# A change to a kernel

A Trainium2 kernel in raw Bass. Each change is traced through the code before it is run; then its result is given, and at the end why.

## The inputs

From the reference program:

~~~python
kernel_name = 'mk_xattn_ffn_d1_seqx_r4_b57ee9'
~~~

The reference program's inputs, by name, type and shape:

~~~text
x: float32 [32, 256, 256]
ctx_1024: float32 [32, 256, 256]
fside_Bx1xSxS2_0: float32 [32, 1, 256, 256]
L0_xattn_Wq: float32 [1024, 256]
L0_xattn_Wk: float32 [1024, 256]
L0_xattn_Wv: float32 [1024, 256]
L0_xattn_Wo: float32 [256, 1024]
L0_ffn_input_ids: int32 [2, 128]
L0_ffn_gate_w: float32 [16, 256]
L0_ffn_gate_b: float32 [16]
L0_ffn_w13: float32 [16, 256, 256]
L0_ffn_w2: float32 [16, 256, 128]
L0_ffn_w13_s: float32 [256, 256]
L0_ffn_w2_s: float32 [256, 128]
~~~

## The kernel

This version passes the check below. Parts that the changes do not touch are left out, as marked.

~~~python
from contextlib import ExitStack
import concourse.bass as bass
from concourse import mybir
F32 = mybir.dt.float32
F32R = mybir.dt.float32r
U32 = mybir.dt.uint32
I32 = mybir.dt.int32
BF16 = mybir.dt.bfloat16
ALU = mybir.AluOpType
ACT = mybir.ActivationFunctionType
AXX = mybir.AxisListType.X
P = 128
EPS = 1e-5
TOPK = 4
ROUTE_SCALE = 2.5
BIG = 3.0e38
DMA = 16
# ... lines 18 to 24 left out
GROUP_START = [sum(GROUP_BATCHES[:g]) for g in range(GROUPS + 1)]
EARLY = GROUP_START[-1] - 1
SET_BATCHES = 2
SET_TILES = SET_BATCHES * BATCH_TILES
SETS = GROUP_START[-1] // SET_BATCHES
GROUP_SETS = [n // SET_BATCHES for n in GROUP_BATCHES]
FIRST_SET = [start // SET_BATCHES for start in GROUP_START]
# ... lines 32 to 59 left out
    def tile(self, n):
        return self.tiles[n % self.size]
# ... lines 62 to 71 left out
class Shared:
    def __init__(self, ctx, nc, B, S, D, n_exp):
# ... lines 74 to 90 left out
        self.s_xnout = [sem(f"s_xnout{i}") for i in range(2)]
# ... lines 92 to 118 left out
        self.router = Router(ctx, nc, self)
# ... lines 120 to 133 left out
    def cleared_here(self, eng, s):
        eng.wait_ge(self.s_zero[s % 2], DMA * sum(self.clears_of(n) for n in range(s % 2, s + 1, 2)))
    def scattered_here(self, eng, b):
        g = sum(b >= start for start in GROUP_START[1:GROUPS])
        turns = (b - GROUP_START[g]) // 2 + 1
        eng.wait_ge(self.s_scat[g][b % 2], BATCH_TILES * TOPK * DMA * turns)
class Router:
    LEAD = N_EXPERTS // 2
    def __init__(self, ctx, nc, shared):
# ... lines 143 to 146 left out
        self.shared = shared
# ... lines 148 to 150 left out
        self.topf = sb("topf", [P, SET_TILES, TOPK])
        self.onehot = [sb(f"onehot{n}", [P, SET_TILES, TOPK, N_EXPERTS], BF16) for n in range(2)]
        self.mask = sb("mask", [P, SET_TILES + 1, N_EXPERTS], BF16)
        self.halves = sb("halves", [P, SET_TILES, 2, N_EXPERTS], BF16)
        self.prod = sb("prod", [P, SET_TILES, TOPK, N_EXPERTS])
        self.taken = sb("taken", [P, SET_TILES, TOPK])
# ... lines 157 to 164 left out
        self.found = sb("found", [P, SET_TILES, TOPK, N_EXPERTS])
        self.spot = [sb(f"spot{n}", [P, SET_TILES * TOPK]) for n in range(4)]
# ... lines 167 to 180 left out
    def choose(self, dve, s, k):
# ... lines 182 to 201 left out
        elif k == 7:
            self.chain.done(dve.tensor_copy(self.topf[:, :, :], self.topi[:, :, 0:TOPK]))
        elif k == 8:
            if s >= 2:
                dve.wait_ge(self.s_slot, s - 1)
            self.chain.done(dve.tensor_tensor(
                onehot, self.shared.iota[:, :].unsqueeze(1).unsqueeze(1).broadcast_to([P, SET_TILES, TOPK, N_EXPERTS]),
                self.topf[:, :, :].unsqueeze(3).broadcast_to([P, SET_TILES, TOPK, N_EXPERTS]), ALU.is_equal))
# ... lines 210 to 214 left out
        elif k == 11:
            self.chain.done(dve.tensor_tensor(self.prod[:, :, :, :], onehot,
                                              sc[:, :, :].unsqueeze(2).broadcast_to([P, SET_TILES, TOPK, N_EXPERTS]), ALU.mult))
# ... lines 218 to 223 left out
        else:
            dve.scalar_tensor_tensor(self.shared.weight[:, SET_TILES * s:SET_TILES * (s + 1), :], self.taken[:, :, :], ROUTE_SCALE,
                                     self.wrec[:, :].unsqueeze(2).broadcast_to([P, SET_TILES, TOPK]), ALU.mult,
                                     ALU.mult).then_inc(self.s_weight, 1)
# ... lines 228 to 244 left out
    PLACE_STEPS = 23
    def place(self, eng, chain, s, k):
        opens = s in FIRST_SET
# ... lines 248 to 257 left out
        if k == 0:
            if not opens:
                chain.done(eng.tensor_tensor(self.over[:, :], count, room, ALU.subtract))
        elif k == 1:
            chain.done(eng.tensor_scalar(self.over[:, :], count if opens else self.over[:, :], P / 2 - 0.5, ROUND_TO_TILE, ALU.add, ALU.add))
        elif k == 2:
            chain.done(eng.tensor_scalar(need, self.over[:, :], ROUND_TO_TILE, float(P) if opens else 0.0, ALU.subtract, ALU.max))
# ... lines 265 to 277 left out
        elif k == 8:
            chain.done(eng.tensor_tensor(fresh, ends, need if opens else self.used[:, :], ALU.subtract))
        elif k == 9:
            if not opens:
                chain.done(eng.tensor_tensor(gap, following, fresh, ALU.subtract))
                chain.done(eng.tensor_tensor(within, for_tiles(room), rank, ALU.subtract))
        elif k == 10:
            chain.done(eng.tensor_tensor(rank, rank, for_tiles(fresh), ALU.add))
            chain.done(eng.tensor_tensor(room, need if opens else self.used[:, :], count, ALU.subtract))
            if not opens:
                chain.done(eng.tensor_scalar(within, within, 0.0, 1.0, ALU.max, ALU.min))
                chain.done(eng.tensor_scalar(kept, need, 1.0, 1.0, ALU.min, ALU.subtract))
        elif k == 11:
            chain.done(eng.tensor_tensor(following, fresh, count, ALU.add))
            if not opens:
                chain.done(eng.tensor_tensor(within, within, for_tiles(gap), ALU.mult))
                chain.done(eng.tensor_tensor(kept, kept, gap, ALU.mult))
        elif k == 12:
            if not opens:
                chain.done(eng.tensor_tensor(rank, rank, within, ALU.add))
                chain.done(eng.tensor_tensor(following, following, kept, ALU.subtract))
        elif k == 13:
            chain.done(eng.tensor_tensor(found[:, :, :, :], self.onehot[s % 2][:, :, :, :],
                                         rank.unsqueeze(2).broadcast_to([P, SET_TILES, TOPK, N_EXPERTS]), ALU.mult))
# ... lines 302 to 304 left out
        elif k == 17:
            chain.done(eng.tensor_tensor(spot.rearrange("p (t j) -> p t j", j=TOPK), found[:, :, :, 0], found[:, :, :, 1], ALU.add))
        elif k == 18:
            chain.done(eng.tensor_scalar(tile, spot, 0.5 - P / 2, ROUND_DOWN_TILE, ALU.add, ALU.add))
            chain.done(eng.tensor_scalar(quad, spot, 0.5 - QUAD_TILES * P / 2, ROUND_DOWN_QUAD, ALU.add, ALU.add))
            chain.done(eng.tensor_scalar(four, spot, float(QUAD_TILES), None, ALU.mult))
        elif k == 19:
            chain.done(eng.tensor_scalar(tile, tile, ROUND_DOWN_TILE, 1.0 / P - QUAD_TILES, ALU.subtract, ALU.mult))
            chain.done(eng.tensor_scalar(quad, quad, ROUND_DOWN_QUAD, 1.0 - 1.0 / P, ALU.subtract, ALU.mult))
# ... lines 314 to 320 left out
    def tabulate(self, dve, g):
        ends = self.ends[:, FIRST_SET[g]:FIRST_SET[g + 1], :].rearrange("p s e -> p (s e)")
# ... lines 323 to 325 left out
        dve.wait_ge(self.s_slot, FIRST_SET[g + 1])
        for q in range(TABLE_COLUMNS[g]):
# ... lines 328 to 334 left out
            self.chain.done(dve.tensor_scalar(back, turn, ROUND_DOWN_EXPERTS, -1.0, ALU.subtract, ALU.mult))
            self.chain.here(dve)
            at = sum(TABLE_COLUMNS[:g]) + q
# ... lines 338 to 342 left out
    shared.attention_operands = operands
def emit_attention(nc, shared, block, ident_dram, gate_wT, gate_b, iota, x, ctxT, mask, wqT, wkT, wvT, woT, x2, w13_sT, w2_sT, w13T, w2T):
    B, S, D = x.shape
    INNER = wqT.shape[1]
    DH = 64
    H = INNER // DH
    NT = S // P
    NK = D // P
    NP = H // 2
    NE = INNER // P
    G = B * H
# ... lines 354 to 391 stand in the diff
    FIRST_CLEAR = 3
    with ExitStack() as ctx:
        def sb(name, shape, dt=F32):
            return ctx.enter_context(nc.sbuf_tensor(name, shape, dt))
        def sem(name):
            return ctx.enter_context(nc.semaphore(name))
        def pair_of(name, shape):
            return sb(name + "_hi", shape, F32R), sb(name + "_lo", shape, F32R)
        assert INNER == ATTENTION_WIDTH
        wq, wk = shared.wqk[0:2], shared.wqk[2:4]
# ... lines 402 to 422 left out
        x_in = Ring(x_tile, sem, "x_in", 4, [P, NT, D], F32)
        c_in = Ring(sb, sem, "c_in", 2, [P, NK, S], F32)
        m_in = Ring(sb, sem, "m_in", 2, [P, NT, S], F32)
        s_x2out = shared.s_rows_out
        assert len(s_x2out) == x_in.size
        xn = shared.rows.tile(2)
        xnT = [pair_of(f"xnT{i}", [P, NK, S]) for i in range(2)]
        cT = [pair_of(f"cT{i}", [P, NK, S]) for i in range(2)]
        V = sb("V", [P, NT, NP, 4, DH], F32R)
        att = pair_of("att", [P, NE, S])
        att_sum = [sb(f"att_sum{i}", [P, S]) for i in range(2)]
        K_HI, Q_HI, K_LO, Q_LO = range(4)
# ... lines 435 to 439 left out
        PT = [pair_of(f"PT{i}", [P, NT, S]) for i in range(PT_RING)]
        ways = shared.rows.tiles[:2] + x_in.tiles[2:0:-1] + E + [c_in.tiles[1], m_in.tiles[1]]
        left_by = {11: 0, 12: 1, 13: 2, 14: 11, 15: 12}
        ways += [ways[first] for first in (0, 1, 2, 0, 1)]
        assert len(ways) == W_O and W_V == 12
# ... lines 445 to 455 left out
        xn2 = shared.rows.tiles[:2]
# ... lines 457 to 462 left out
        assert COPIES == SET_TILES
        st62, mv2 = sb("st62", [P, NT, 6]), sb("mv2", [P, NT, 2])
        veps2, rstd2 = sb("veps2", [P, NT]), sb("rstd2", [P, NT])
        s_bn2, s_agg2, s_veps2, s_rstd2, s_xn2 = (sem(n) for n in ("s_bn2", "s_agg2", "s_veps2", "s_rstd2", "s_xn2"))
# ... lines 467 to 474 left out
        assert len(s_stage) == W_O
        s_const = sem("s_const")
        s_pj, s_hi, s_pjfree = sem("s_pj"), sem("s_hi"), sem("s_pjfree")
# ... lines 478 to 481 left out
        s_chi, s_clo = sem("s_chi"), sem("s_clo")
        uses, number = {}, {}
        def use(step, what):
            number[what] = len(number)
            uses.setdefault(step, []).append(what)
# ... lines 487 to 489 left out
        for g in range(G - H + WO_STEPS[-1] + 1):
            b, h = divmod(g, H)
            if g < G and g // 2 + QK_LEAD < G // 2:
                use(g, ("kq"[g % 2], g // 2 + QK_LEAD))
            for part, at in enumerate(WO_STEPS):
                n, late = divmod(g - at, H)
                if late == 0 and 0 <= n < B:
                    use(g, ("wo", n, part))
            if h == XT_STEP and b + 1 < B:
                use(g, ("xT", b + 1))
            if h == RT_STEP and 0 <= b - 2 < EARLY:
                use(g, ("rT", b - 2))
            ends = b - 2 == EARLY - 1
            if 0 <= b - 2 < EARLY and h == LG_STEP - (END_STEPS if ends else 0):
                use(g, ("lg", b - 2))
            if 0 <= b - 2 < EARLY and h == LT_STEP - (END_STEPS - 1 if ends else 0) and ((b - 2) % SET_BATCHES == SET_BATCHES - 1 or ends):
                use(g, ("lt", (b - 2) // SET_BATCHES))
            if g in RANKS_AT:
                use(g, ("rk", RANKS_AT.index(g)))
            for part, at in enumerate(V_STEPS):
                n, late = divmod(g - at, H)
                if late == 0 and n < B and (n or at >= 0):
# ... lines 512 to 520 left out
            for i in range(K_HERE[0], Q_HERE[0]):
                weight(i)
            for what in first[1:]:
                part(what)
            for i in range(Q_HERE[0], V_HERE[0]):
                weight(i)
        WO_LAST = 2 * NT - 1
        assert len(V_STEPS) == 2 * NT == len(WO_STEPS)
        def qk_buf(pair):
            return pair % QK_RING
        def half(a):
            return slice(a * DH, (a + 1) * DH)
        def stacked_here(eng, pair, a):
            eng.wait_ge(s_qkst[pair % 2][a], 2 * DMA * (pair // 2 + 1))
        shared.finished = [(s_pj, len(number)), (shared.s_warm, 1), (router.s_weight, SETS - 1), (s_attlo, G // 2)]
        @block.sync
        def _(sp):
            def load_x(n):
                if n < B:
                    if n >= x_in.size:
                        sp.wait_ge(s_x2out[n % x_in.size], DMA * (n // x_in.size))
                        sp.wait_ge(s_xn2, NT * (min(n - x_in.size, EARLY - 1) + 1))
                    sp.dma_start(x_in.tile(n)[:, :, :], x[n].rearrange("(p t) d -> p t d", p=P)).then_inc(x_in.sem(n), DMA)
            def load_context(n):
                if n < B:
                    if n >= c_in.size:
                        sp.wait_ge(s_clo, n - c_in.size + 1)
                    elif n:
                        sp.wait_ge(s_wlo, ways.index(c_in.tile(n)) + 1)
                    sp.dma_start(c_in.tile(n)[:, :, :], ctxT[n].rearrange("(p k) s -> p k s", p=P)).then_inc(c_in.sem(n), DMA)
            def load_mask(n):
                if n < B:
                    if n >= 2:
                        sp.wait_ge(s_max, H * (n - 1))
                    elif n:
                        sp.wait_ge(s_wlo, ways.index(m_in.tile(n)) + 1)
# ... lines 557 to 565 left out
            def stack(pair):
                src, to = qk_sp[qk_buf(pair)], qk_st[pair % 2]
                sp.wait_ge(s_pjfree, number[("q", pair)] + 1)
# ... lines 569 to 576 left out
            def store(b):
                sp.wait_ge(s_pjfree, number[("wo", b, WO_LAST)] + 1)
                sp.dma_start(x2[b].rearrange("(p t) d -> p t d", p=P), x_in.tile(b)[:, :, :]).then_inc(
                    s_x2out[b % x_in.size], DMA)
# ... lines 581 to 588 left out
            def store_normed(b):
                sp.wait_ge(s_xn2, NT * (b + 1))
                sp.dma_start(shared.xn_rows[b].rearrange("(p t) d -> p t d", p=P), xn2[b % 2][:, :, :]).then_inc(
                    shared.s_xnout[b % 2], DMA)
            def load_normed(b):
                sp.wait_ge(shared.s_xnout[b % 2], DMA * (b // 2 + 1))
# ... lines 595 to 607 left out
            sp.wait_ge(s_wlo, ways.index(x_in.tile(1)) + 1)
# ... lines 609 to 614 left out
            for g in steps:
                b, h = divmod(g, H)
# ... lines 617 to 626 left out
                if h == XN_OUT_STEP and 0 <= b - 2 < EARLY:
# ... lines 628 to 630 left out
                if g == SHARED_STEP - 6:
                    sp.wait_ge(s_clo, B)
                    for m, source in ((0, w13_sT.rearrange("(k p) n -> p k n", p=P)), (1, w2_sT)):
                        to = c_in.tiles[m][:, 0, :] if m else c_in.tiles[m][:, :, :]
                        sp.dma_start(to, source).then_inc(shared.s_sw, DMA)
                    sp.wait_ge(s_pj, number[("xT", B - 1)] + 1)
                    sp.dma_start(xn[:, :, :], shared.xn_rows[0].rearrange("(p t) d -> p t d", p=P)).then_inc(shared.s_first_rows[0], DMA)
                    for n in range(2):
                        kept = B - x_in.size + n
                        sp.wait_ge(s_x2out[n], DMA * (kept // x_in.size + 1))
                        sp.wait_ge(s_xn2, NT * (kept + 1))
                        sp.dma_start(x_in.tile(n)[:, :, :], shared.xn_rows[n + 1].rearrange("(p t) d -> p t d", p=P)).then_inc(
                            shared.s_first_rows[n + 1], DMA)
                if g == WEIGHTS_STEP - 4:
                    sp.wait_ge(s_pj, number[("v", B - 1, 2 * NT - 1)] + 1)
                    for n in range(2):
                        shared.load_weights(sp, n, w13T, w2T)
                if 0 <= g - WEIGHTS_STEP < 4:
                    sp.wait_ge(s_pj, number[("q", B * NP - 1)] + 1)
                    for n in range(2 * (g - WEIGHTS_STEP) + 2, 2 * (g - WEIGHTS_STEP) + 4):
                        shared.load_weights(sp, n, w13T, w2T)
                if h == CM_STEP:
                    load_context(b + 1)
                    load_mask(b + 1)
                if h == WO_STEPS[-1] - H and b:
# ... lines 656 to 658 left out
        def _(pool):
# ... lines 660 to 664 left out
            pool.wait_ge(s_qkz, 4)
            pool.memset(shared.ones[:, :], 1.0).then_inc(s_ones, 1)
            pool.wait_ge(s_ones, 1)
            pool.iota(rowcol[:, :], [[1, P]], base=0, channel_multiplier=-1,
                      allow_small_or_imprecise_dtypes=True).then_inc(s_iota, 1)
            pool.iota(shared.tile_at[:, :], [[P * P, max(TABLE_COLUMNS)]], base=0, channel_multiplier=P,
                      allow_small_or_imprecise_dtypes=True).then_inc(s_iota, 1)
            router.clear_leads(pool)
            pool.wait_ge(router.s_lead, router.LEADS)
            def split_context(b):
# ... lines 675 to 682 stand in the diff
                pool.wait_ge(s_atthi, pair + 1)
                j = pair % NP
                pool.tensor_tensor(att[1][:, j, :], att_sum[pair % 2][:, :], f32(att[0][:, j, :]), ALU.subtract).then_inc(s_attlo, 1)
            def inverse_std(b):
                pool.wait_ge(s_agg, b + 1)
                pool.tensor_scalar(veps[:, :], mv[:, :, 1], EPS, None, ALU.add).then_inc(s_veps, 1)
                pool.wait_ge(s_veps, b + 1)
                pool.tensor_tensor(rstd[:, :], veps[:, :], mhalf[:, :], ALU.pow).then_inc(s_rstd, 1)
            def inverse_std2(b):
                pool.wait_ge(s_agg2, b + 1)
# ... lines 693 to 706 stand in the diff
                    if b % SET_BATCHES == 0:
                        pool.wait_ge(router.s_slot, b // SET_BATCHES + 1)
                        shared.cleared_here(pool, b // SET_BATCHES)
                    sv.wait(pool, b)
                pool.indirect_dma_start(
                    out=shared.sorted_rows[g], out_offset=bass.IndirectOffsetOnAxis(ap=shared.slot[:, b * NT + t, j:j + 1], axis=0),
# ... lines 713 to 718 stand in the diff
                    i = wo_weight(g)
                    hi, lo = chunks[i][1]
                    pool.wait_ge(s_whi, i + 1)
                    pool.tensor_tensor(lo, staged(i), f32(hi), ALU.subtract).then_inc(s_olo, 1)
                n = g - SUM_LAG
                if n >= 0 and n % 2:
                    att_lo(n // 2)
                pool.wait_ge(s_exp, g + 1)
                pool.wait_ge(s_rinv, g + 1)
                e, r = E[g % E_RING], g % E_RING
# ... lines 729 to 742 stand in the diff
                    router.place(pool, router.placing, s, k)
                if g in scatter_at:
                    scatter(*scatter_at[g])
            for pair in range((G - SUM_LAG) // 2, G // 2):
                att_lo(pair)
        @block.tensor
        def _(pe):
            def bank(what):
                n = number[what]
                if n >= 2:
                    pe.wait_ge(s_pjfree, n - 1)
                return pj[n % 2]
            def fill(what):
# ... lines 756 to 763 left out
                elif kind == "rT":
                    pe.wait_ge(s_xn2, NT * (n + 1))
                    for t in range(NT):
                        for k in range(NK):
                            last = pe.transpose(ps[:, k * S + t * P:k * S + (t + 1) * P],
                                                xn2[n % 2][:, t, k * P:(k + 1) * P], ident[:, :])
                elif kind == "lg":
                    if n == 0:
                        pe.wait_ge(s_gatelo, 1)
                    pe.wait_ge(s_pjfree, number[("rT", n)] + 1)
# ... lines 774 to 777 left out
                elif kind == "lt":
                    pe.wait_ge(s_pjfree, number[("lg", min((n + 1) * SET_BATCHES, EARLY) - 1)] + 1)
                    last = pe.transpose(ps[:, 0:P], lgT[:, :], ident[:, :])
                elif kind == "rk":
                    last = router.ranks(pe, n, ps)
                elif kind == "v":
# ... lines 784 to 787 left out
                    for k in range(NK):
                        last = split_products(
                            pe, ps[:, :], [c[:, k, t * P:(t + 1) * P] for c in cT[n % 2]],
                            [w[:, k, half_at * 512:(half_at + 1) * 512] for w in wv], k == 0, k == NK - 1)
                elif kind == "q":
# ... lines 793 to 795 left out
                    pe.wait_ge(s_pjfree, number[("xT", b)] + 1)
# ... lines 797 to 800 left out
                elif kind == "k":
# ... lines 802 to 805 left out
                    for k in range(NK):
                        last = split_products(
                            pe, ps[:, 0:S], [w[:, k, j * P:(j + 1) * P] for w in wk],
                            [c[:, k, :] for c in cT[b % 2]], k == 0, k == NK - 1)
# ... lines 810 to 818 left out
                last.then_inc(s_pj, 1)
# ... lines 820 to 839 left out
            def values(g):
                pair, a = divmod(g, 2)
                b, j = divmod(pair, NP)
                pe.wait_ge(s_ptlo, g + 1)
                if a == 0 and j % (NP // 2) == 0:
                    pe.wait_ge(s_pjfree, number[("v", b, NT - 1 if j == 0 else 2 * NT - 1)] + 1)
                if g >= 2:
                    pe.wait_ge(s_sum, g - 1)
                for k in range(NT):
                    for part in range(2):
                        last = pe.matmul(pV[g % 2][:, 0:S], V[:, k, j, 2 * a:2 * a + 2, :],
                                         PT[g % PT_RING][part][:, k, :], start=k + part == 0, stop=k == NT - 1 and part == 1)
                last.then_inc(s_PV, 1)
# ... lines 853 to 855 left out
            for g in steps:
# ... lines 857 to 865 left out
                if 0 <= g - PV_LAG < G:
                    values(g - PV_LAG)
# ... lines 868 to 870 left out
        def _(act):
# ... lines 872 to 874 left out
            def hi_part(what):
# ... lines 876 to 878 left out
                act.wait_ge(s_pj, number[what] + 1)
                ps = pj[number[what] % 2]
                if kind == "xT":
                    if n >= 2:
                        act.wait_ge(s_pj, number[("q", (n - 1) * NP - 1)] + 1)
                    last = act.activation(xnT[n % 2][0][:, :, :], ps[:, :].rearrange("p (k s) -> p k s", k=NK), ACT.Copy)
                elif kind == "rT":
                    if n:
                        act.wait_ge(s_pj, number[("lg", n - 1)] + 1)
                    last = act.activation(xrT[0][:, :, :], ps[:, :].rearrange("p (k s) -> p k s", k=NK), ACT.Copy)
                elif kind == "v":
                    half_at, t = divmod(what[2], NT)
                    if n and t == 0:
                        act.wait_ge(s_PV, (n - 1) * H + (half_at + 1) * H // 2)
# ... lines 893 to 901 left out
            for g in steps:
# ... lines 903 to 934 left out
                if 0 <= n < G and n % 2:
# ... lines 936 to 938 left out
                    if b and j % (NP // 2) == 0:
                        act.wait_ge(s_pj, number[("wo", b - 1, NT - 1 if j == 0 else WO_LAST)] + 1)
                    act.activation(att[0][:, j, :], att_sum[pair % 2][:, :], ACT.Copy).then_inc(s_atthi, 1)
                if g == H:
# ... lines 943 to 945 left out
                if g == SHARED_STEP:
                    act.wait_ge(s_pj, number[("v", B - 1, 2 * NT - 1)] + 1)
                    act.wait_ge(shared.s_sw, 2 * DMA)
                    act.activation(shared.sw13[0][:, :, 0:2 * EXPERT_WIDTH], c_in.tiles[0][:, :, :], ACT.Copy)
                    act.activation(shared.sw13[0][:, :, 2 * EXPERT_WIDTH:], shared.gate[:, :, :], ACT.Copy)
                    act.activation(shared.sw2[0], c_in.tiles[1][:, 0, :], ACT.Copy).then_inc(shared.s_swhi, 1)
                if g in SET_FROM:
                    t = SET_FROM.index(g)
                    act.wait_ge(s_pjfree, number[("lt", t)] + 1)
                    router.exponentials(act, t)
            act.activation(shared.warm[:, :], shared.gate_b[:, 0:1], ACT.Silu).then_inc(shared.s_warm, 1)
        @block.vector
        def _(dve):
            his = [0]
            def statistics(b, t):
                if t == 0:
                    x_in.wait(dve, b)
                dve.bn_stats(st6[:, t, :], x_in.tile(b)[:, t, :]).then_inc(s_bn, 1)
# ... lines 964 to 968 left out
            def apply_norm(b, t):
                if t == 0:
                    dve.wait_ge(s_rstd, b + 1)
                    if b:
                        dve.wait_ge(s_pj, number[("xT", b - 1)] + 1)
                dve.tensor_scalar(xn[:, t, :], x_in.tile(b)[:, t, :], mv[:, t, 0:1], rstd[:, t:t + 1],
                                  ALU.subtract, ALU.mult).then_inc(s_xn, 1)
            def statistics2(b, t):
                dve.wait_ge(s_pjfree, number[("wo", b, NT + t)] + 1)
                if b and t == 0:
                    dve.wait_ge(s_xn2, NT * b)
                dve.bn_stats(st62[:, t, :], x_in.tile(b)[:, t, :]).then_inc(s_bn2, 1)
# ... lines 981 to 985 left out
            def lo_part(what):
                kind, n = what[0], what[1]
                ps = pj[number[what] % 2]
                if kind == "lg":
                    dve.wait_ge(s_pj, number[what] + 1)
                    turn, at = divmod(n, SET_BATCHES)
                    if at == 0 and turn:
                        dve.wait_ge(s_pj, number[("lt", turn - 1)] + 1)
# ... lines 994 to 996 left out
                    last.then_inc(s_pjfree, 1)
                    return
                if kind == "lt":
                    dve.wait_ge(s_pj, number[what] + 1)
                    tiles = min(SET_BATCHES, EARLY - n * SET_BATCHES) * NT
                    dve.reduce_sum(router.sc[n % 2][:, 0:tiles, :],
                                   ps[:, 0:tiles * 2 * N_EXPERTS].rearrange("p (t i e) -> p t e i", t=tiles, i=2), AXX).then_inc(s_pjfree, 1)
                    return
                if kind == "rk":
                    dve.wait_ge(s_pj, number[what] + 1)
                    router.keep_ranks(dve, n, ps).then_inc(s_pjfree, 1)
                    return
                if kind == "wo":
                    dve.wait_ge(s_pj, number[what] + 1)
                    half_at, t = divmod(what[2], NT)
                    if half_at:
                        dve.wait_ge(s_pjfree, number[("wo", n, t)] + 1)
                    xt = x_in.tile(n)[:, t, :]
                    last = dve.tensor_tensor(xt, ps[:, 0:D], xt, ALU.add)
                    last.then_inc(s_pjfree, 1)
# ... lines 1017 to 1019 left out
                if kind == "rT":
                    hi, lo = xrT
                    last = dve.tensor_tensor(lo[:, :, :], ps[:, :].rearrange("p (k s) -> p k s", k=NK), f32(hi[:, :, :]), ALU.subtract)
                elif kind == "xT":
                    hi, lo = xnT[n % 2]
                    last = dve.tensor_tensor(lo[:, :, :], ps[:, :].rearrange("p (k s) -> p k s", k=NK), f32(hi[:, :, :]), ALU.subtract)
                elif kind == "v":
                    half_at, t = divmod(what[2], NT)
                    j = half_at * NP // 2
                    hi, lo = (V[:, t, j:j + NP // 2, at, :] for at in (slice(0, 4, 3), slice(1, 3)))
                    last = dve.tensor_tensor(lo, ps[:, :].rearrange("p (j a d) -> p j a d", a=2, d=DH), f32(hi), ALU.subtract)
                else:
                    plain = qk_sp[qk_buf(n)]
                    hi, lo = (K_HI, K_LO) if kind == "k" else (Q_HI, Q_LO)
                    last = dve.tensor_tensor(plain[:, lo, :], ps[:, 0:S], f32(plain[:, hi, :]), ALU.subtract)
                last.then_inc(s_pjfree, 1)
# ... lines 1036 to 1041 left out
            def weight_lo(i):
                hi, lo = chunks[i][1]
                dve.wait_ge(s_whi, i + 1)
                dve.tensor_tensor(lo, staged(i), f32(hi), ALU.subtract).then_inc(s_wlo, 1)
# ... lines 1046 to 1051 left out
            for g in steps:
                b, h = divmod(g, H)
                if 0 <= g < G:
                    r = g % E_RING
                    dve.wait_ge(s_S, g + 1)
                    if g < E_RING:
                        dve.wait_ge(s_wlo, ways.index(E[g]) + 1)
# ... lines 1059 to 1078 left out
                if 0 <= g - T_LAG < G:
                    n = g - T_LAG
                    dve.wait_ge(s_pthi, n + 1)
                    hi, lo = PT[n % PT_RING]
                    dve.tensor_tensor(lo[:, :, :], pT[n % 2][:, :, :], f32(hi[:, :, :]), ALU.subtract).then_inc(s_ptlo, 1)
# ... lines 1084 to 1108 left out
                if g == SHARED_STEP + 1:
# ... lines 1110 to 1112 left out
                    dve.tensor_tensor(shared.sw2[1], c_in.tiles[1][:, 0, :], f32(shared.sw2[0]), ALU.subtract).then_inc(shared.s_swlo, 1)
# ... lines 1114 to 1124 left out
def emit_experts(nc, shared, block, x2, w13T, w2T, out):
    B, S, D = x2.shape
    N_EXP = w13T.shape[0]
    INTER = w2T.shape[1]
    NT, NK = S // P, D // P
    H1 = 2 * INTER
    LAST = B - 1
    router = shared.router
# ... lines 1133 to 1139 left out
    waiting = [b for b in range(B) if b not in PARKED]
    for g in range(GROUPS):
        for k in range(PAIRS_OF[g]):
            units.append(("sorted", g, k))
            while len(waiting) > ENDING and first_c[g] + k + 1 >= sorted_before(waiting[0] // SET_BATCHES) + 4 * (waiting[0] % SET_BATCHES) + 2:
                units.append(("dense", waiting.pop(0)))
# ... lines 1146 to 1156 left out
    LATE_RANKS = {SETS - 2: 0, SETS - 1: CHOOSE_AT + 9}
    LATE_PLACES, POOL_PLACES = 3, 2
    LATE_STEPS = -(-router.PLACE_STEPS // LATE_PLACES)
    POOL_STEPS = -(-router.PLACE_STEPS // POOL_PLACES)
    TABLE_AT = LATE_RANKS[SETS - 1] + LATE_STEPS + 1
    scattered = shared.scattered_before
    BATCH_STEPS, SCATTER_FROM = 4, 10
    scatter_at, fetch_at, at = {}, {}, SCATTER_FROM
# ... lines 1165 to 1184 left out
    for n, step in enumerate(gather_of):
# ... lines 1186 to 1227 left out
    with ExitStack() as ctx:
# ... lines 1229 to 1264 left out
        NXT, NGA = len(xT), len(gate_act)
        hT = [pair_of(f"ehT{n}", [P, NT, P]) for n in range(2)] + [shared.hidden_third]
        NHT = len(hT)
# ... lines 1268 to 1301 left out
        def turned(i):
            return sum(is_sorted(n) for n in range(i))
# ... lines 1304 to 1339 left out
        def _(sp):
# ... lines 1341 to 1347 left out
            def xn_stored(b):
                sp.wait_ge(shared.s_xnout[b % 2], DMA * (b // 2 + 1))
            def load_dense(b):
                m = before_last.index(b)
                if m >= NLN:
                    sp.wait_ge(s_T, worked(at_dense[before_last[m - NLN]]) + 1)
                if m == READY:
                    xn_stored(EARLY - 1 - (EARLY - 1) % 2)
                sp.wait_ge(shared.s_xnout[b % 2], DMA * (b // 2 + 1))
                sp.dma_start(x_ln[m % NLN][:, :, :], rows_of(shared.xn_rows[b])).then_inc(s_xln[m % NLN], DMA)
            def load_acc(use):
# ... lines 1359 to 1362 left out
                if acc_of[use] == NACC - 1 and acc_turn[use] == 0:
                    xn_stored(EARLY - 1 - EARLY % 2)
# ... lines 1365 to 1397 left out
            def load_to_scatter(b):
# ... lines 1399 to 1401 left out
                sp.wait_ge(shared.s_xnout[b % 2], DMA * (b // 2 + 1))
                sp.dma_start(to_scatter[n % 2][:, :, :], rows_of(shared.xn_rows[b])).then_inc(s_toscat[n % 2], DMA)
            def spread_experts(g):
                sp.wait_ge(router.s_ended, g + 1)
                for q in range(TABLE_COLUMNS[g]):
                    n, at = min(P, 2 * PAIRS_OF[g] - q * P), 2 * first_c[g] + q * P
                    column = sum(TABLE_COLUMNS[:g]) + q
                    sp.dma_start(expert_of[0:1, at:at + n], shared.ended[0:n, column:column + 1]).then_inc(s_et[g], DMA)
            attention_done(sp)
            for i in STEPS:
                if is_a("dense", i + 5) and not is_last(i + 5) and before_last.index(units[i + 5][1]) >= READY:
# ... lines 1413 to 1418 left out
                if i == TABLE_AT + 1:
# ... lines 1420 to 1433 left out
        def _(pool):
# ... lines 1435 to 1440 left out
            def split_second(e):
# ... lines 1442 to 1444 left out
                pool.tensor_tensor(split2(e, 1), shared.raw_weights(e)[1], f32(split2(e, 0)), ALU.subtract).then_inc(s_w2lo, 1)
# ... lines 1446 to 1448 left out
            def scatter(b, t, j):
                g = sum(b >= start for start in GROUP_START[1:GROUPS])
                n = b - scattered
                if t + j == 0:
                    if b % SET_BATCHES == 0:
                        pool.wait_ge(router.s_slot, b // SET_BATCHES + 1)
                        shared.cleared_here(pool, b // SET_BATCHES)
# ... lines 1456 to 1479 left out
            for i in STEPS:
# ... lines 1481 to 1485 left out
                if 0 <= at < POOL_STEPS:
                    if at == 0:
                        pool.wait_ge(s_placed, 1)
                    for k in range(POOL_PLACES * at, min(POOL_PLACES * (at + 1), router.PLACE_STEPS)):
                        router.place(pool, router.placing, SETS - 2, k)
                if i in scatter_at or i in gathers_at:
                    keep_pace(i)
                for b, t, j in scatter_at.get(i, ()):
# ... lines 1494 to 1497 left out
        def _(pe):
            def transposed(i):
# ... lines 1500 to 1502 left out
                    rows = xn_last
                elif u[0] == "dense":
                    m = before_last.index(u[1])
                    pe.wait_ge(s_xln[m % NLN], DMA * (m // NLN + 1))
                    rows = x_ln[m % NLN]
                else:
                    c = sorted_number(i)
                    q = c // 2
                    pe.wait_ge(s_xg[q % NXG], DMA * (q // NXG + 1))
                    rows = xg[q % NXG][:, quad_tiles(c), :]
                w = worked(i)
                if w >= 2:
                    pe.wait_ge(s_xlo, w - 1)
                for t in range(NT):
                    for k in range(NK):
                        last = pe.transpose(pT[w % 2][:, k, t * P:(t + 1) * P], rows[:, t, k * P:(k + 1) * P], shared.ident[:, :])
                last.then_inc(s_T, 1)
            experts = {}
            def gate_up(i):
                u, w = units[i], worked(i)
                pe.wait_ge(s_xlo, w + 1)
                if w >= 2:
                    pe.wait_ge(s_hid, w - 1)
                if u[0] == "dense":
                    if i == 0:
                        pe.wait_ge(shared.s_swlo, 1)
# ... lines 1529 to 1539 left out
                else:
# ... lines 1541 to 1545 left out
                    if k2 % 2 == 0:
                        _, values = nc.values_load_multi_w_load_instructions(
                            expert_of[0:1, 2 * (first_c[g] + k2):2 * (first_c[g] + k2) + 4], engines=[pe.engine], min_val=0, max_val=N_EXP - 1,
                            skip_runtime_bounds_check_because="held below the number of experts")
                        for n2 in range(4):
                            experts[g, 2 * k2 + n2] = values[n2]
# ... lines 1552 to 1568 left out
            def down(i):
# ... lines 1570 to 1572 left out
                done_d, done_s = (sum(is_a(kind, n) for n in earlier) for kind in ("dense", "sorted"))
# ... lines 1574 to 1587 left out
            for i in STEPS:
# ... lines 1589 to 1596 left out
                for s, at in LATE_RANKS.items():
                    if i == at:
                        router.ranks(pe, s, pR).then_inc(s_rank, 1)
        @block.scalar
        def _(act):
            ATTENTION_INPUT_FROM = 6
            def weight_hi(e):
                shared.weights_here(act, e)
                if e == ATTENTION_INPUT_FROM:
                    for n in range(4):
                        act.wait_ge(shared.s_rows_out[n], DMA * (B // 4))
# ... lines 1608 to 1622 left out
            def keep_logits(i):
                w = worked(i)
                act.wait_ge(s_GU, w + 1)
                act.activation(router.sc[SET % 2][:, NT:2 * NT, :], pR[:, 0:NT * N_EXP].rearrange("p (t e) -> p t e", t=NT), ACT.Copy).then_inc(s_lg, 1)
# ... lines 1627 to 1649 left out
            for i in STEPS:
# ... lines 1651 to 1664 left out
                if i == CHOOSE_AT:
                    act.wait_ge(s_lg, 1)
                    router.exponentials(act, SET)
        @block.vector
        def _(dve):
# ... lines 1670 to 1674 left out
            def weight_lo(e):
                dve.wait_ge(s_whi, e + 1)
                dve.tensor_tensor(split13(e, 1), shared.raw_weights(e)[0], f32(split13(e, 0)), ALU.subtract).then_inc(s_w13lo, 1)
# ... lines 1678 to 1686 left out
            def shift():
                dve.wait_ge(s_norm, INVERSE)
                dve.scalar_tensor_tensor(nmr[:, :], mv[:, :, 0], -1.0, rstd[:, :], ALU.mult, ALU.mult).then_inc(s_norm, 1)
            def x_lo(i):
# ... lines 1691 to 1694 left out
                hi, lo = xT[w % NXT]
                dve.tensor_tensor(lo[:, :, :], pT[w % 2][:, :, :], f32(hi[:, :, :]), ALU.subtract).then_inc(s_xlo, 1)
            def hidden(i):
                w = worked(i)
                dve.wait_ge(s_act, w + 1)
                dve.tensor_tensor(gate_act[w % NGA][:, :, :], up_part(i), gate_act[w % NGA][:, :, :], ALU.mult).then_inc(s_hid, 1)
            def hidden_lo(i):
                w = worked(i)
                dve.wait_ge(s_hhi, w + 1)
                hi, lo = hT[w % NHT]
                dve.tensor_tensor(lo[:, :, :], hidden_source(i), f32(hi[:, :, :]),
                                  ALU.subtract).then_inc(s_hlo, 1)
# ... lines 1707 to 1714 left out
            def combine(n, part):
# ... lines 1716 to 1718 left out
                if part:
                    dve.wait_ge(s_chain, half_of[n])
                    for j in range(TOPK // 2, TOPK):
                        last = dve.scalar_tensor_tensor(row, cbuf[n % NCB][:, j, :], shared.weight[:, n, j:j + 1], row, ALU.mult, ALU.add)
                        if j < TOPK - 1:
# ... lines 1724 to 1726 left out
                dve.wait_ge(s_cg[n % NCB], TOPK * DMA * (n // NCB + 1))
                if joins[b] and at_dense[b] + 5 <= gather_of[n] + COMBINE:
                    dve.wait_ge(s_yde, turn_of[b] + 1)
                if t == 0:
                    acc_here(dve, use)
                    dve.wait_ge(router.s_weight, b // SET_BATCHES + 1)
                for j in range(TOPK // 2):
                    last = dve.scalar_tensor_tensor(row, cbuf[n % NCB][:, j, :], shared.weight[:, n, j:j + 1], row, ALU.mult, ALU.add)
# ... lines 1735 to 1740 left out
            for i in STEPS:
# ... lines 1742 to 1765 left out
                for turn, (s, at) in enumerate(LATE_RANKS.items()):
                    if i == at:
                        dve.wait_ge(s_rank, turn + 1)
                        router.keep_ranks(dve, s, pR).then_inc(s_placed, 1)
                        dve.wait_ge(s_placed, turn + 1)
                        if s == SETS - 1:
                            dve.wait_ge(router.s_slot, s)
# ... lines 1773 to 1779 left out
def program(nc, ins, out):
    B, S, D = ins["x"].shape
    n_exp = ins["gate_wT"].shape[1]
    x2 = nc.dram_tensor("x_plus_attention", [B, S, D], F32, kind="Internal").ap()
    comb = nc.dram_tensor("combination_weights", [B, n_exp, S], F32, kind="Internal").ap()
    with ExitStack() as ctx:
        shared = Shared(ctx, nc, B, S, D, n_exp)
# ... lines 1787 to 1789 left out
def kernel(**inputs):
# ... lines 1791 to 1808 left out
    ins = {n: nc.dram_tensor(f"in_{n}", a.shape, mybir.dt.from_np(a.dtype), kind="ExternalInput").ap()
# ... lines 1810 to 1814 left out
~~~

## The check

Each version is built for the chip and then run in the instruction-level simulator with its race detector on. The run must end, and the outputs must be finite and agree with the reference within bounds. A version can fail by a data race, a semaphore race, a deadlock, NaN or inf, wrong values, a read of memory that it has not written, or a refusal by the build. The simulator fills memory that was never written with NaN and refuses most reads of bytes that still belong to an earlier tile.

## Change 1, to the kernel above

~~~diff
--- before.py
+++ after.py
@@ -354,38 +354,42 @@
     EXP_LAG, T_LAG, PV_LAG, SUM_LAG = 1, 3, 4, 5
     E_RING, PT_RING, QK_RING = 5, 3, 3
     QK_LEAD = QK_RING - 1
-    CM_STEP, CS_STEP = 1, 3
-    BN_STEPS, AG_STEP, XN_STEPS, XT_STEP = (0, 2), 4, (6, 8), 9
+    CM_STEP, CS_STEPS = 1, (3, 5)
+    BN_STEPS, AG_STEP, XN_STEPS, XT_STEP = (0, 2), 4, (8, 9), 10
     V_STEPS = (12 - H, 13 - H, 4, 5)
-    WO_STEPS = (14, H, H + 6, H + 8)
-    BN2_STEPS, AG2_STEP, XN2_STEP, XN_OUT_STEP, RT_STEP, LG_STEP, LT_STEP = (10, 11), 12, 13, 0, 2, 7, 8
+    WO_STEPS = (15, H + 1, H + 7, H + 9)
+    BN2_STEPS, AG2_STEP, XN2_STEPS, XN_OUT_STEP, RT_STEP, LG_STEP, LT_STEP = (10, 11), 12, (13, 15), 4, 3, 6, 8
     END_STEPS = 2
     router = shared.router
     SET_FROM = [(SET_BATCHES * s + SET_BATCHES + 1) * H + LT_STEP + 1 for s in range(SETS - 1)]
-    RANK_STEP = 10
+    RANK_STEP = 11
     RANKS_AT = [(SET_BATCHES * s + SET_BATCHES + 2) * H + RANK_STEP for s in range(EARLY_SETS)]
     CHOICE_AT = {10: (0,), 11: (1,), 13: (2, 3), 14: (4,), 15: (5, 6), 17: (7, 8), 19: (11,), 21: (9,), 22: (10,), 23: (12, 13), 24: (14, 15)}
     def choice_start(s):
         return (SET_BATCHES * s + SET_BATCHES + 1) * H
-    PLACES = 2
+    PLACES = {3: 2, 5: 2, 6: 3, 7: 2, 8: 1, 11: 2, 12: 3, 13: 2, 14: 3, 15: 2, 16: 1}
+    PLACED = max(PLACES) + 1
+    assert sum(PLACES.values()) == router.PLACE_STEPS
     place_at = {}
     for s in range(EARLY_SETS):
-        for k in range(router.PLACE_STEPS):
-            place_at.setdefault(RANKS_AT[s] + 1 + k // PLACES, []).append((s, k))
-    SCATTER_STEPS = 1.9
-    scatter_at, step = {}, 0.0
+        k = 0
+        for later, some in PLACES.items():
+            place_at[RANKS_AT[s] + later] = [(s, n) for n in range(k, k + some)]
+            k += some
+    SCATTER_STEPS = 2
+    scatter_at, step = {}, 0
     for b in range(EARLY_SETS * SET_BATCHES):
-        step = max(step, RANKS_AT[b // SET_BATCHES] + 2 + (router.PLACE_STEPS - 1) // PLACES)
+        step = max(step, RANKS_AT[b // SET_BATCHES] + PLACED)
         if step + SCATTER_STEPS * BATCH_TILES * TOPK >= G:
             break
         for n in range(BATCH_TILES * TOPK):
-            scatter_at[int(step)] = (b, n // TOPK, n % TOPK)
+            scatter_at[step] = (b, n // TOPK, n % TOPK)
             step += SCATTER_STEPS
     scattered = 1 + max(b for b, t, j in scatter_at.values())
     reload_at = {step - 8: b for step, (b, t, j) in scatter_at.items() if t + j == 0}
     shared.scattered_before = scattered
     assert len(scatter_at) == scattered * BATCH_TILES * TOPK and len(reload_at) == scattered and max(scatter_at) < G
-    TABLE_AT = RANKS_AT[FIRST_SET[1] - 1] + 4 + (router.PLACE_STEPS - 1) // PLACES
+    TABLE_AT = RANKS_AT[FIRST_SET[1] - 1] + PLACED + 3
     SHARED_STEP = G - H + V_STEPS[-1] + 3
     WEIGHTS_STEP = G - 4
     clear_after = [(s, n) for s in range(SETS) for n in range(units_filled(s) - shared.clears_of(s), units_filled(s))]
@@ -675,8 +679,9 @@
                 if b >= 2:
                     pool.wait_ge(s_pj, max(number[("k", b * NP - NP - 1)], number[("v", b - 2, 2 * NT - 1)]) + 1)
                 c_in.wait(pool, b)
+                pool.tensor_copy(cT[b % 2][0][:, :, :], c_in.tile(b)[:, :, :]).then_inc(s_chi, 1)
+            def split_context_low(b):
                 hi, lo = cT[b % 2]
-                pool.tensor_copy(hi[:, :, :], c_in.tile(b)[:, :, :]).then_inc(s_chi, 1)
                 pool.wait_ge(s_chi, b + 1)
                 pool.tensor_tensor(lo[:, :, :], c_in.tile(b)[:, :, :], f32(hi[:, :, :]), ALU.subtract).then_inc(s_clo, 1)
             def att_lo(pair):
@@ -693,14 +698,14 @@
                 pool.tensor_scalar(veps2[:, :], mv2[:, :, 1], EPS, None, ALU.add).then_inc(s_veps2, 1)
                 pool.wait_ge(s_veps2, b + 1)
                 pool.tensor_tensor(rstd2[:, :], veps2[:, :], mhalf[:, :], ALU.pow).then_inc(s_rstd2, 1)
-            def apply_norm2(b):
-                pool.wait_ge(s_rstd2, b + 1)
-                if b >= 2:
-                    pool.wait_ge(shared.s_xnout[b % 2], DMA * (b // 2))
-                    pool.wait_ge(s_pj, number[("rT", b - 2)] + 1)
-                for t in range(NT):
-                    pool.tensor_scalar(xn2[b % 2][:, t, :], x_in.tile(b)[:, t, :], mv2[:, t, 0:1], rstd2[:, t:t + 1],
-                                       ALU.subtract, ALU.mult).then_inc(s_xn2, 1)
+            def apply_norm2(b, t):
+                if t == 0:
+                    pool.wait_ge(s_rstd2, b + 1)
+                    if b >= 2:
+                        pool.wait_ge(shared.s_xnout[b % 2], DMA * (b // 2))
+                        pool.wait_ge(s_pj, number[("rT", b - 2)] + 1)
+                pool.tensor_scalar(xn2[b % 2][:, t, :], x_in.tile(b)[:, t, :], mv2[:, t, 0:1], rstd2[:, t:t + 1],
+                                   ALU.subtract, ALU.mult).then_inc(s_xn2, 1)
             def scatter(b, t, j):
                 g = sum(b >= start for start in GROUP_START[1:GROUPS])
                 if t + j == 0:
@@ -713,6 +718,7 @@
                     in_=sv.tile(b)[:, t, :], in_offset=None).then_inc(shared.s_scat[g][b % 2], DMA)
             inverse_std(0)
             split_context(0)
+            split_context_low(0)
             for g in range(G):
                 b, h = divmod(g, H)
                 if wo_weight(g) is not None:
@@ -729,14 +735,16 @@
                 for t in range(NT):
                     last = pool.tensor_scalar(e[:, t, :], e[:, t, :], rinv[:, r, t:t + 1], 1.0, ALU.mult, ALU.mult)
                 last.then_inc(s_norm, 1)
-                if h == CS_STEP and b + 1 < B:
+                if h == CS_STEPS[0] and b + 1 < B:
                     split_context(b + 1)
+                if h == CS_STEPS[1] and b + 1 < B:
+                    split_context_low(b + 1)
                 if h == AG_STEP and b + 1 < B:
                     inverse_std(b + 1)
                 if h == AG2_STEP and 0 <= b - 1 < EARLY:
                     inverse_std2(b - 1)
-                if h == XN2_STEP and 0 <= b - 1 < EARLY:
-                    apply_norm2(b - 1)
+                if h in XN2_STEPS and 0 <= b - 1 < EARLY:
+                    apply_norm2(b - 1, XN2_STEPS.index(h))
                 for s, k in place_at.get(g, ()):
                     if k == 0:
                         pool.wait_ge(s_pjfree, number[("rk", s)] + 1)
~~~

### Trace

1. Hunk by hunk.
   - Constants: `CS_STEPS`, `XN_STEPS` (8, 9), `XT_STEP` 10, `WO_STEPS` (15, H+1, H+7, H+9), `XN2_STEPS` (13, 15), `XN_OUT_STEP` 4, `RT_STEP` 3, `LG_STEP` 6, `RANK_STEP` 11. These move projections in the two `pj` banks, DVE norms and SP stores.
   - `PLACES` becomes a dict, and `SCATTER_STEPS` goes from 1.9 to 2. This touches `place_at`, `scatter_at`, `reload_at`, `TABLE_AT`.
   - `split_context` is cut in two (`cT`, `s_chi`, `s_clo`).
   - `apply_norm2` is issued per `t` (`xn2`, `s_xn2`).
   - The prologue and the Pool loop call the new halves.

2. Sizes. `ps[:, k * S + t * P...]` and 512-wide V halves fit H = 16, NP = 8, NT = 2, NK = 2. A batch has BATCH_TILES * TOPK = 8 scatters, consistent with 2 tiles of 4. B itself stays a symbol.

3. Context split. `split_context(b)` keeps the wait on the last k of batch b-2 and on its last v, then `c_in.wait`, then the copy with `s_chi`. `split_context_low(b)` binds `hi, lo` itself, waits `s_chi >= b + 1`, subtracts and raises `s_clo`. Could the low write overtake the readers of the old `cT[b % 2][1]`? Pool already passed the `s_pj` wait earlier in its queue, so no.
   - Could `c_in.tile(b)` be reloaded between halves? `load_context(n)` waits `s_clo >= n - 1`, which only the low half raises. Closed.
   - Trips: the prologue does both for 0; b=0 does h=3 and h=5 for 1; the last is (B-2)H+5 for B-1. So `s_clo` reaches B. `sp.wait_ge(s_clo, B)` sits at SHARED_STEP-6 = (B-1)H+2, later. The first consumers of batch b+1's context, k and v, are at h=12, after h=5.

4. `apply_norm2(b, t)`. At t=0 it waits `s_rstd2 >= b+1`, the store of b-2 (`s_xnout`) and rT of b-2. At t=1 these have already passed on the same queue. Each tile raises `s_xn2` by 1, so NT*(b+1) still means both tiles. Between h=13 and h=15, can `mv2` or `rstd2` be overwritten? The next `statistics2` waits `s_xn2 >= NT * b` at its t=0, and the next `inverse_std2` waits `s_agg2` behind that. Closed. The Pool loop stops at G; the last batch needing it is EARLY-1. With EARLY = B-1 (taking B = GROUP_START[-1]) that is B-2, handled in batch B-1 at h=13 and h=15, step G-1, inside the range.

5. Readers of `xn2`. `store_normed(b)` at (b+2)H+4 and rT at (b+2)H+3 both wait `NT * (b + 1)`; the data is produced at (b+1)H+15. In the end case b+2 = B, steps G+3 and G+4 lie inside the use range, which ends at G+9. Pool's step (b+1)H+15 depends on the scores of that step, not on the later rT, so no loop of waits forms.

6. Logits at the end. For `ends`, lg is at 6-2 = 4 and lt at 8-1 = 7, with rT at 3. PE's lg waits `s_pjfree` for rT, one step earlier. Does DVE, freeing rT near G+3, wait on PE work later than lg? At G+3 or G+4 it can only want transposes and sums of n <= G-1, whose PV ran on PE by step G+3. No cycle appears. At G+7 wo part 2 is numbered before lt, and both banks are taken by number with `s_pjfree >= n - 1`.

7. Norm and xT. `apply_norm` at 8 and 9 follows `inverse_std` at 4; xT is at 10; k and q of the next batch's first pair fall at 12 and 13, v at 12 and 13. q waits `s_pjfree` of xT, which is numbered earlier. The `xn` overwrite waits xT of b-1. Closed.

8. Output projection. Half 0 at 15 and 17 needs pairs 0 to 3; the last head, 7, is lowered by Pool at step 7+5 = 12. Half 1 at 23 and 25 needs head 15, lowered at 20. Are the `att` slots overwritten too soon? ACT writes j=0 of the next batch at step H+6 = 22 after waiting `wo` part 1 (step 17), and j=4 at 30 after WO_LAST (25). `att_lo` follows `s_atthi`. Both orders are by semaphore.

9. Does DVE block on itself? `statistics2(b, t)` at h=10 and h=11 waits `s_pjfree` of wo parts 2 and 3, issued at h=7 and h=9, and DVE does those frees itself. The gaps shrink from 4 and 3 steps to 3 and 2. The step at which `lo_part` runs is in left-out lines. With about two fills per step and two banks, PE cannot go on unless the frees keep within about one step, so a gap of 2 suffices. The lt chain also has a gap of 2: lt at 8, DVE's choice from 10.

10. SP. `store(b-1)` moves with `WO_STEPS[-1] - H` to h=9. It blocks until the wo at that step is freed; scores at that time use stacks issued two pairs earlier. `load_x(n)` waits `s_x2out` and `s_xn2`, now reached at (n-3)H+9 and (n-3)H+15, before batch n-1's statistics. Its issue step is left out.

11. Placement. The counts 2+2+3+2+1+2+3+2+3+2+1 = 23 match PLACE_STEPS, and k runs in ascending order. Rank at RANKS_AT, first place three steps later, still under the `s_pjfree` wait at k=0. The last is at +16, scatter from PLACED = 17. The next set ranks at +32, after this set's place ends. `choose` k=8 for set s waits `s_slot >= s - 1`; set s-2 is placed by 2sH+27, while the choice comes at (2s+3)H+17. No backlog.

12. Scatter. Starts: 4H+11+17 = 92 for b=0, then 108, 124; set 1 starts at 124 as well, so `max` agrees. Batch b starts at (5+b)H+12. The break comes when start+16 >= G, so b = B-7 is last and `scattered` = B-6. The old pacing ended b = B-7 at (B-1)H+6.4 and stopped at B-6, giving the same count, so the expert phase sees the same split. Keys are distinct integers two apart, and the largest, (B-1)H+10, is below G. Reload at (5+b)H+4 follows the store at (b+2)H+4, with `s_xnout` waited.

13. Table. `TABLE_AT` is RANKS+20, past the last place step at +16; `tabulate` also waits `s_slot`. Even if group 0 held all sets up to SETS-3, it falls at (B-1)H+15 = G-1, still inside the loop.

14. Weighing. No wait was removed, only moved or split, and every moved producer stays ahead of its reader. The riskiest access is the second `xn2` tile written at h=15 and stored and transposed a few steps on; `sp.wait_ge(s_xn2, NT * (b + 1))` and PE's same wait close it. What remains is a deadlock through unseen issue order on DVE or SP, judged small. The forecast is a pass.

Verdict before the run: it passes the check (chance of passing: 88 in 100).

### Result

The version failed with a data race.

~~~text
PsumBankConflict: PSUM bank conflict (core 0): PE WRITE(epT1) and the earlier DVE READ(pj1) both use PSUM bank 1, partitions 0-31, and nothing orders them: the earlier instruction is DVE instruction #5151 and engine PE is only synchronized with DVE instructions through #5150.
Prior Instruction I-40924 : DVE TensorTensor wait:S[s_pjfree]>=887 out=[dt.float32@x_in3_set+256:[[512, 128], [1, 256]]] in=[dt.float32@pj1_set:[[512, 128], [1, 256]], dt.float32@x_in3_set+256:[[512, 128], [1, 256]]] op=AluOpType.add  update:S[s_pjfree]++1
Current Instruction I-42901 :  PE Matmult wait:S[s_first_rows1]>=16 out=[dt.float32@epT1_set:[[512, 128], [1, 128]]] in=[dt.float32@ident_set:[[128, 128], [1, 128]], dt.float32@rows3_set:[[512, 128], [1, 128]]] start_tensor_calc=True stop_tensor_calc=True is_transpose=True tile_size=(128, 128) tile_position=(0, 0) 
~~~

## Trying a fix

PE's expert transpose writes `epT1` in bank 1 while DVE #5151 may still read `pj1`; PE is ordered only through #5150. The read adds into `x_in3_set+256` after `s_pjfree` >= 887: it is `wo` part 3 of the last batch, numbered last. `shared.finished` names `s_pj`, which shows the bank filled, not read. Its only DVE count, `router.s_weight`, rises for set SETS-2 at choice step (B-1)H+24 = G+8. Part 3 used to fall at G+8 too, likely ahead of that choice; `WO_STEPS` ending in H+9 moves it to G+9, behind it. A repair must give the hand-over a count raised by that read itself. Appending `s_pjfree` at `len(number)` keeps the new steps; moving the choice would leave the order accidental.

~~~diff
--- before.py
+++ after.py
@@ -537,5 +537,5 @@
         def stacked_here(eng, pair, a):
             eng.wait_ge(s_qkst[pair % 2][a], 2 * DMA * (pair // 2 + 1))
-        shared.finished = [(s_pj, len(number)), (shared.s_warm, 1), (router.s_weight, SETS - 1), (s_attlo, G // 2)]
+        shared.finished = [(s_pj, len(number)), (shared.s_warm, 1), (router.s_weight, SETS - 1), (s_attlo, G // 2), (s_pjfree, len(number))]
         @block.sync
         def _(sp):
~~~

Every numbered use ends in one `s_pjfree` increment on DVE, so `len(number)` is reached exactly when the last bank read completes. That read needs only attention work already issued by PE, so the extra wait closes no loop. The risk is in left-out lines: the use of `shared.finished` on PE is inferred from the message, and another tensor reused early may have been hidden. A pass is expected. Chance of passing: 88 in 100.

The patched version passed the check.

The pass bears out that the missing order was on the last bank read; it does not identify #5150. The try's "must" is too strict: a count raised by a DVE compute instruction after the read would order PE too, though it would rest on the order of DVE's queue. The patch cures the fault, on a simulator only and not on a chip. Any other engine that waits on the whole list now waits for the last bank read as well, whether it touches the banks or not. That PE waits on `shared.finished` rests on left-out lines. The whole new schedule stays, and `pj0` is covered too.

## Why change 1 failed

A PSUM bank goes to its next writer only after the last reader on another engine has finished. PE's `bank` waits `n - 1`, which guards the next numbered fill; after the last fill there is none, and `transposed` waits `s_xlo` only when `w >= 2`. Before the change, likely, the choice's later increment on DVE's queue covered the read.

On a chip the Trainium skill's PSUM page says such an overlap is neither arbitrated nor stalled: it raises PSUM_COLLISION and readers mostly get wrong data.

The trace in hindsight. Step 8 stopped short, though what it states holds. It placed half 1 "at 23 and 25" and then asked only about overwriting `att`, not who next writes the pj bank after the last `wo`. Step 14's "every moved producer stays ahead of its reader" left out the opposite direction: a moved reader and the next writer of its bank. Its "What remains is a deadlock" was therefore false: an unordered PSUM access remained too.

The printed code showed the risk: `shared.finished` held no `s_pjfree`, and the last step in `CHOICE_AT`, 24, equals the old last `wo` step H+8 but lies below the new H+9. The patched version closes that gap with one more entry in the list.

Step 12 also slips: the old pacing puts the end of batch B-7 at (B-1)H+5.4, not 6.4 (start 23 past (B-4)H, plus 30.4). The count of B-6 stands.

To carry over. When a schedule change moves the last reader of a PSUM bank at the end of a phase, find the next phase's first writer of that bank and the semaphore that orders it after that read; a count raised earlier on the reader's queue does not cover it.
